# A change to a kernel

A Trainium2 kernel in raw Bass. Each change is traced through the code before it is run; then its result is given, and at the end why.

## The inputs

From the reference program:

~~~python
kernel_name = 'mk_adj_preln_d2_adj_512_130db9'
_drawn_inputs = setup_inputs
def setup_inputs(seed: int = 0):
    np.random.seed(seed)
    _w = jnp.asarray
    def _rec_inputs():
        import jax
        import jax.numpy as jnp
        _gk = jax.random.key(seed)
        x = 7.22e-05 + 1 * jax.random.normal(jax.random.fold_in(_gk, 1), (64, 256, 512), jnp.float32)
        _a = jax.random.bernoulli(jax.random.fold_in(_gk, 2), 0.125, (64, 256, 256))
        _a = jnp.logical_or(_a, jnp.swapaxes(_a, -1, -2))
        _a = jnp.logical_or(_a, jnp.eye(256, dtype=bool))
        _af = _a.astype(jnp.float32)
        _af = _af * jax.random.uniform(jax.random.fold_in(_gk, 3), (64, 256, 256), jnp.float32, 0.05, 1)
        adj = _af
        return x, adj
    x, adj = _rec_inputs()
    def _L0_gnn_setup():
        import jax, jax.numpy as jnp
        import numpy as np
        B, N, D = (8, 2048, 512)
        key = jax.random.key(seed)
        ks = jax.random.split(key, 8)
        scale = 0.5 / np.sqrt(D)
        x = jax.random.normal(ks[0], (B, N, D), dtype=jnp.float32)
        adj = jax.random.uniform(ks[1], (B, N, N), dtype=jnp.float32)
        Wq_w = jax.random.normal(ks[2], (D, D), dtype=jnp.float32) * scale
        Wk_w = jax.random.normal(ks[3], (D, D), dtype=jnp.float32) * scale
        Wv_w = jax.random.normal(ks[4], (D, D), dtype=jnp.float32) * scale
        Wq_b = jnp.zeros((D,), dtype=jnp.float32)
        Wk_b = jnp.zeros((D,), dtype=jnp.float32)
        Wv_b = jnp.zeros((D,), dtype=jnp.float32)
        return {'x': x, 'adj': adj, 'Wq_w': Wq_w, 'Wq_b': Wq_b, 'Wk_w': Wk_w, 'Wk_b': Wk_b, 'Wv_w': Wv_w, 'Wv_b': Wv_b}
    _L0_gnn_all = _L0_gnn_setup()
    _L0_gnn_in = {k: v for k, v in _L0_gnn_all.items() if k in ('Wq_w', 'Wq_b', 'Wk_w', 'Wk_b', 'Wv_w', 'Wv_b', )}
    del _L0_gnn_all
    def _L1_gnn_setup():
        import jax, jax.numpy as jnp
        import numpy as np
        EPS = 1e-06
        key = jax.random.key(seed)
        k1, k2, k3 = jax.random.split(key, 3)
        B, N, F, O = (8, 4096, 512, 512)
        x = jax.random.normal(k1, (B, N, F), dtype=jnp.float32)
        adj = jax.random.uniform(k2, (B, N, N), dtype=jnp.float32)
        W = jax.random.normal(k3, (O, 2 * F), dtype=jnp.float32) * (1.0 / np.sqrt(2 * F))
        return {'x': x, 'adj': adj, 'W': W}
    _L1_gnn_all = _L1_gnn_setup()
    _L1_gnn_in = {k: v for k, v in _L1_gnn_all.items() if k in ('W', )}
    del _L1_gnn_all
    return {
        "x": x,
        "adj": adj,
        "L0_gnn_Wq_w": _L0_gnn_in["Wq_w"],
        "L0_gnn_Wq_b": _L0_gnn_in["Wq_b"],
        "L0_gnn_Wk_w": _L0_gnn_in["Wk_w"],
        "L0_gnn_Wk_b": _L0_gnn_in["Wk_b"],
        "L0_gnn_Wv_w": _L0_gnn_in["Wv_w"],
        "L0_gnn_Wv_b": _L0_gnn_in["Wv_b"],
        "L1_gnn_W": _L1_gnn_in["W"],
    }
def setup_inputs(seed=0):
    import zlib
    import numpy as np
    out = dict(_drawn_inputs(seed))
    spreads = {'L0_gnn_Wq_b': (0.0, 0.1), 'L0_gnn_Wk_b': (0.0, 0.1), 'L0_gnn_Wv_b': (0.0, 0.1)}
    factors = {}
    for name, (base, spread) in spreads.items():
        noise = np.random.default_rng([zlib.crc32(name.encode()), seed]).standard_normal(out[name].shape)
        drawn = base * np.exp(spread * noise) if base else spread * noise
        out[name] = jnp.asarray(drawn.astype(out[name].dtype))
    for name, factor in factors.items():
        out[name] = (out[name] * factor).astype(out[name].dtype)
    return out
~~~

## The kernel

This version passes the check below. Parts that the changes do not touch are left out, as marked.

~~~python
from contextlib import ExitStack
import concourse.bass as bass
from concourse import mybir
F32 = mybir.dt.float32
F32R = mybir.dt.float32r
I32 = mybir.dt.int32
ALU = mybir.AluOpType
ACT = mybir.ActivationFunctionType
AX_X = mybir.AxisListType.X
P = 128
LN_EPS = 1e-5
DEG_EPS = 1e-6
Q = 32
A11, A12, S1, S3, S2, A22, S4 = range(1, 8)
B11, B21, T3, T1, T2, T4, B22 = range(1, 8)
PRODUCTS = (A11, A12, S1, S2, S3, A22, S4)
WEIGHTS = (B11, B21, T1, T2, T3, T4, B22)
ROUNDS = 2
PER_PAIR = len(PRODUCTS) * ROUNDS
X_BANK, Y_BANK, Z_BANK = (4, 2), (5, 6), (7, 3)
KP_BANK, V_BANK, SCORE_BANK = (5, 6, 2, 7), (3, 7, 0, 1), (0, 1)
AZ_BANK, AV_BANK, SUM_BANK = (1, 0, 4, 2), (3, 1, 0, 4), 7
LAST_AZ_BANK, LAST_AV_BANK, LAST_SUM_BANK = (1, 0, 7, 3), (5, 3, 7, 1), 6
TR_BANK = 6
def products_done(p, r):
    return ROUNDS * p + r + 1
def gnn_layers(nc, x, x_t, adj, adj_t, wq, bq, wk, bk, wv_t, bv, w1_t, out):
    graphs, nodes, dim = x.shape
    G = 2
    PAIRS = graphs // G
    NT = nodes // P
    T = G * NT
    DT = dim // P
    N = T * P
# ... lines 35 to 39 left out
    turned_d = nc.dram_tensor("turned_store", (2, G, P // Q, Q, P // Q, DT * NT * Q), F32, kind="Internal").ap()
    n_d = nc.dram_tensor("n_store", (2, P, DT, dim), F32, kind="Internal").ap()
    t_d = nc.dram_tensor("t_store", (2, P, DT, dim), F32, kind="Internal").ap()
    with ExitStack() as ctx:
        def sb(name, shape, dt=F32):
            return ctx.enter_context(nc.sbuf_tensor(name, shape, dt))
        def sem(name):
            return ctx.enter_context(nc.semaphore(name))
# ... lines 48 to 54 left out
        with nc.sbuf_tensor("g_full", [P, 2, 2, N], F32) as g_full:
# ... lines 56 to 65 left out
        at_h, at_l = sb("at_h", [P, T, nodes], F32R), sb("at_l", [P, T, nodes], F32R)
        x_in = sb("x_in", [P, T, dim])
        xb = sb("xb", [P, T, dim])
        x1 = sb("x1", [P, T, dim])
        h = sb("h", [P, T, dim])
        y = sb("y", [P, dim])
        adjT = sb("adjT", [P, T, nodes])
        with nc.sbuf_tensor("z_full", [P, ROUNDS, dim], F32) as z_full:
            z_sum = (z_full[:, 0], z_full[:, 1])
        sum_h, sum_l = sb("sum_h", [P, G, nodes], F32R), sb("sum_l", [P, G, nodes], F32R)
        w = sb("w", [P, G, NT, nodes])
        ha1 = tuple(w[:, r, :, :].rearrange("p t n -> p (t n)") for r in range(ROUNDS))
        adj_in = w[:, :, :, :].rearrange("p g t n -> p (g t) n")
        wb_parts = w[:, :, :, :].rearrange("p g t n -> p g (t n)")
        blocks = sb("blocks", [P, Q // 8, DT, NT, Q])
        turned = sb("turned", [P, G, P // Q, DT, NT, Q])
        adj_last = blocks[:, :, :, :, :].rearrange("p j c t b -> p (j c t b)").rearrange("p (t n) -> p t n", n=nodes)
        turned_w = turned[:, :, :, :, :, :].rearrange("p g i c t b -> p (g i c t b)").rearrange("p (t o) -> p t o", o=dim)
        wh_raw = (x1[:, 0:2, :], x1[:, 2:4, :])
# ... lines 85 to 104 left out
        bank = [ctx.enter_context(nc.psum_tensor(f"bank{b}", [P, 512], F32)) for b in range(8)]
# ... lines 106 to 116 left out
        mixed, mix_high, mix_split = sem("mixed"), sem("mix_high"), sem("mix_split")
# ... lines 118 to 133 left out
        combined, part_high, part_split = sem("combined"), sem("part_high"), sem("part_split")
        at_high, at_split = sem("at_high"), sem("at_split")
        kp_psum, kp_high, kp_split = sem("kp_psum"), sem("kp_high"), sem("kp_split")
        v_psum, v_high, v_split = sem("v_psum"), sem("v_high"), sem("v_split")
        p_psum, z_summed = sem("p_psum"), sem("z_summed")
        p0_copied, u2_copied, u3_copied = sem("p0_copied"), sem("u2_copied"), sem("u3_copied")
        ha1_done, ha0_done = sem("ha1_done"), sem("ha0_done")
        z_high, z_split = sem("z_high"), sem("z_split")
        score_psum, exp_done = sem("score_psum"), sem("exp_done")
        w_done, w_high, w_split, w_summed = sem("w_done"), sem("w_high"), sem("w_split"), sem("w_summed")
        sum_taken = sem("sum_taken")
        sum_high, sum_split = sem("sum_high"), sem("sum_split")
        sum_psum, sum_inv_done = sem("sum_psum"), sem("sum_inv_done")
        av_psum, x1_done = sem("av_psum"), sem("x1_done")
        az_psum, y_done, x2_done = sem("az_psum"), sem("y_done"), sem("x2_done")
        def steps(engine, first_step, step, last_step, final_step):
            first_step()
            step(1)
            with engine.Fori(2, PAIRS - 1) as i:
                step(i)
            last_step(PAIRS - 1)
            final_step(PAIRS)
        def is_first(i):
            return isinstance(i, int) and i == 1
        def turned_tile(t):
            return turned[:, t // NT, :, :, t % NT, :].rearrange("p i c b -> p c i b")
        def by_blocks(transposed, t):
            return transposed[:, :, t * P:(t + 1) * P].rearrange("p c (i b) -> p c i b", b=Q)
        def quarter(g, k):
            return turned[:, g, :, 2 * k:2 * k + 2, :, :].rearrange("p i c t b -> p i (c t) b")
        def is_last(j):
            return isinstance(j, int) and j == PAIRS - 1
        def staged(j):
            place = xb[:, 0, :] if is_last(j) else y[:, :]
            return place.rearrange("p (i k b) -> p i k b", i=P // Q, b=Q)
        def part_source(j, m):
            return {A11: quarter(0, 0), A12: quarter(0, 1), A22: quarter(1, 1), S3: quarter(1, 0)}.get(m, staged(j))
        def part_blocks(part):
            return part.rearrange("p (k i b) -> p i k b", i=P // Q, b=Q)
        def split_w(engine, i, g):
            engine.wait_ge(w_high, G * i + g + 1)
            engine.tensor_tensor(w_l[:, g], w[:, g], w_h[:, g].bitcast(F32), ALU.subtract).then_inc(w_split, 1)
            engine.wait_ge(w_split, G * i + g + 1)
            engine.tensor_tensor(w[:, g, 0, :], w[:, g, 0, :], w[:, g, 1, :], ALU.add).then_inc(w_summed, 1)
        block = ctx.enter_context(nc.Block())
        @block.sync
        def _(sp):
            def load_x(i):
                sp.dma_start(x_in[:, :, :], x_d[i]).then_inc(x_loaded, 16)
            def load_adjT(i):
                sp.dma_start(adjT[:, :, :], adjT_d[i]).then_inc(adjT_loaded, 16)
            def store_blocks(k, g, blocks_done, count, stored):
                sp.wait_ge(blocks_done, count)
                sp.dma_start(turned_d[k, g].rearrange("i a j n -> (i a) (j n)"),
                             blocks[:, :, :, :, :].rearrange("p j c t b -> p (j c t b)")).then_inc(stored[g], 16)
            def load_turned(k, g, moved):
                for jj in range(P // Q):
                    sp.dma_start(turned[jj * Q:(jj + 1) * Q, g].rearrange("a i c t b -> a i (c t b)"),
                                 turned_d[k, g, :, :, jj].rearrange("i a n -> a i n")).then_inc(moved[g], 16)
            def move_h(i):
                for g in range(G):
                    store_blocks(0, g, h_turned, T * (i - 1) + NT * (g + 1), h_stored)
                    sp.wait_ge(h_stored[g], 16 * i)
                    load_turned(0, g, h_moved)
            def move_g(j):
                for g in range(G):
                    store_blocks(1, g, g_turned, T * j + NT * (g + 1), g_stored)
                    sp.wait_ge(g_stored[g], 16 * (j + 1))
                    load_turned(1, g, g_moved)
            def store_t(k, done):
                sp.wait_ge(mix_split, done)
                sp.dma_start(t_d[0, :, 2 * k:2 * k + 2, :], at_w[0].bitcast(F32)).then_inc(t_stored, 16)
                sp.dma_start(t_d[1, :, 2 * k:2 * k + 2, :], at_w[1].bitcast(F32)).then_inc(t_stored, 16)
            def load_t(i):
                sp.wait_ge(kp_psum, DT * (i + 1))
                sp.dma_start(n_h[:, :, :].bitcast(F32), t_d[0]).then_inc(t_loaded, 16)
                sp.dma_start(n_l[:, :, :].bitcast(F32), t_d[1]).then_inc(t_loaded, 16)
            def load_n(j, p):
                half = slice(2 * (p - 2), 2 * (p - 1))
                sp.wait_ge(p_psum, PER_PAIR * j + products_done(p, 1))
                sp.dma_start(n_h[:, half, :].bitcast(F32), n_d[0, :, half, :]).then_inc(n_loaded, 16)
                sp.dma_start(n_l[:, half, :].bitcast(F32), n_d[1, :, half, :]).then_inc(n_loaded, 16)
            def load_adj(i):
                sp.wait_ge(sum_split, i + 1)
                sp.dma_start(adj_in, adj_d[i]).then_inc(adj_loaded, 16)
            def store_out(j, src):
                for t in range(T):
                    sp.wait_ge(x2_done, T * j + t + 1)
                    sp.dma_start(out_d[j, t], src[:, t, :]).then_inc(out_stored[t], 16)
# ... lines 223 to 226 left out
            sp.dma_start(bq_c[:, :], bq.rearrange("(t p) -> p t", p=P),
                         allow_slow_non_contiguous=True).then_inc(bias_loaded, 16)
            sp.dma_start(bk_c[:, :], bk.rearrange("(t p) -> p t", p=P),
                         allow_slow_non_contiguous=True).then_inc(bias_loaded, 16)
            load_x(0)
            sp.dma_start(bv_b[:, :], bv.rearrange("(a d) -> a d", a=1).to_broadcast([P, dim])).then_inc(bv_loaded, 16)
# ... lines 233 to 244 left out
            def first_step():
                move_h(1)
                store_t(0, T1)
                load_adj(0)
                store_t(1, T2)
                sp.wait_ge(at_split, 1)
                load_adjT(1)
# ... lines 252 to 271 left out
            def last_step(i):
                j = i - 1
                move_g(j)
                load_t(i)
                move_g(i)
                sp.dma_start(adj_last, adj_d[i]).then_inc(adj_loaded, 16)
                store_out(j, x1)
            def final_step(i):
                store_out(i - 1, x_in)
# ... lines 281 to 284 left out
        def _(pool):
# ... lines 286 to 293 left out
            def scale_and_shift(n, i, g):
                tiles = slice(NT * g, NT * g + NT)
                pool.wait_ge(moments_done[n], 2 * (G * i + g + 1))
                pool.tensor_tensor(rs[n][:, 0, tiles], var_eps[n][:, tiles], minus_half[:, :],
                                   ALU.pow).then_inc(rstd_done[n], 1)
                pool.wait_ge(rstd_done[n], 2 * (G * i + g) + 1)
                pool.tensor_tensor(half_rstd[n][:, tiles], rs[n][:, 0, tiles], minus_half[:, :],
                                   ALU.mult).then_inc(rstd_done[n], 1)
                pool.wait_ge(rstd_done[n], 2 * (G * i + g) + 2)
                pool.tensor_tensor(rs[n][:, 1, tiles], mean_sum[n][:, tiles], half_rstd[n][:, tiles],
                                   ALU.mult).then_inc(shift_done[n], 1)
            def add_bv(i, t):
                if t == 0:
                    pool.wait_ge(x_loaded, 16 * (i + 1))
                pool.tensor_tensor(xb[:, t, :], x_in[:, t, :], bv_b[:, :], ALU.add).then_inc(xb_done, 1)
            def low_hT(i, t):
                pool.wait_ge(hT_high, T * (i - 1) + t + 1)
                pool.tensor_tensor(by_blocks(hT_l, t), turned_tile(t), by_blocks(hT_h, t).bitcast(F32),
                                   ALU.subtract).then_inc(hT_split, 1)
            def low_part(j, m):
                pool.wait_ge(part_high, 7 * j + m)
                pool.tensor_tensor(part_blocks(part_l[m]), part_source(j, m), part_blocks(part_h[m]).bitcast(F32),
                                   ALU.subtract).then_inc(part_split, 1)
            def low_mix(m):
                hi, lo = at_w if m in (T1, T2) else (mix_h[m][:, :, :], mix_l[m][:, :, :])
                pool.wait_ge(mix_high, m)
                pool.tensor_tensor(lo, mix_raw[m], hi.bitcast(F32), ALU.subtract).then_inc(mix_split, 1)
            def mix(dst, a, b):
                pool.tensor_tensor(dst, a, b, ALU.subtract).then_inc(mixed, 1)
            def low_sum(i):
                pool.wait_ge(sum_high, i + 1)
                pool.tensor_tensor(sum_l[:, :, :], w[:, :, 0, :], sum_h[:, :, :].bitcast(F32),
                                   ALU.subtract).then_inc(sum_split, 1)
            def low_at(i):
                pool.wait_ge(at_high, i + 1)
                pool.tensor_tensor(at_l[:, :, :], adjT[:, :, :], at_h[:, :, :].bitcast(F32),
                                   ALU.subtract).then_inc(at_split, 1)
            def begin(i):
                for t in range(T):
                    pool.wait_ge(x1_done, T * (i - 1) + t + 1)
                    add_bv(i, t)
                    if t in (1, 2):
                        scale_and_shift(1, i - 1, t - 1)
# ... lines 337 to 342 left out
            def first_step():
# ... lines 344 to 348 left out
                mix(wb_parts, wh_raw[1], wh_raw[0])
                for g in range(G):
                    scale_and_shift(0, 1, g)
                low_mix(T3)
                pool.wait_ge(mixed, 1)
                mix(wh_raw[0], wh_raw[0], wz_raw[0])
                low_mix(T1)
                pool.wait_ge(mixed, 2)
                pool.wait_ge(b22_split, 1)
                low_sum(0)
                mix(wh_raw[1], wh_raw[1], wh_raw[0])
                pool.wait_ge(mixed, 3)
                mix(wz_raw[1], wz_raw[1], wh_raw[1])
                for t in range(NT):
                    low_hT(1, t)
                low_mix(T2)
                low_at(0)
            def step(i):
                j = i - 1
                begin(i)
                if is_first(i):
                    low_mix(T4)
                split_w(pool, i, 0)
                scale_and_shift(0, i + 1, 0)
                low_part(j, A11)
                low_part(j, A12)
                scale_and_shift(0, i + 1, 1)
                low_part(j, S1)
                low_part(j, S3)
                split_w(pool, i, 1)
                for m in (S2, A22, S4):
                    low_part(j, m)
                low_sum(i)
                for t in range(T):
                    low_hT(i + 1, t)
                low_at(i)
            def last_step(i):
                j = i - 1
                begin(i)
                split_w(pool, i, 0)
                low_part(j, A11)
                low_part(j, A12)
                split_w(pool, i, 1)
                low_sum(i)
                for m in (S1, S3, S2, A22):
                    low_part(j, m)
                scale_and_shift(1, i, 0)
                low_part(j, S4)
                scale_and_shift(1, i, 1)
            def final_step(i):
                j = i - 1
                low_part(j, A11)
                low_part(j, A12)
                for m in (S1, S3, S2, A22):
                    low_part(j, m)
                low_at(j)
                low_part(j, S4)
            steps(pool, first_step, step, last_step, final_step)
        @block.tensor
        def _(pe):
            def product(dst, terms, start=True, stop=True, more=False):
                for n, (lh, ll, rh, rl) in enumerate(terms):
                    first, last = start and n == 0, stop and n == len(terms) - 1
                    pe.matmul(dst, lh, rh, start=first, stop=False, skip_group_check=more)
                    pe.matmul(dst, lh, rl, start=False, stop=False, skip_group_check=more)
                    mm = pe.matmul(dst, ll, rh, start=False, stop=last, skip_group_check=more)
                return mm
            def turn_first(dt):
                if dt == 0:
                    pe.wait_ge(h_done[0], T)
                if dt >= 2:
                    pe.wait_ge(first_split, dt - 1)
                for t in range(T):
                    mm = pe.transpose(bank[TR_BANK + dt % 2][:, t * P:(t + 1) * P], h[:, t, dt * P:(dt + 1) * P], ident[:, :])
                mm.then_inc(first_psum, 1)
            for o in range(DT):
                pe.wait_ge(wqk_loaded[o], 32)
                for t in range(DT):
                    mm = pe.matmul(bank[t][:, :], xb[:, o, t * P:(t + 1) * P], x1[:, o, :],
                                   start=(o == 0), stop=(o == DT - 1))
                    if o == DT - 1:
                        mm.then_inc(setup_psum, 1)
            pe.wait_ge(ident_done, 1)
            turn_first(0)
# ... lines 433 to 435 left out
            ones_f = y[:, 0:P]
            pe.matmul(bank[5][:, :], ones_f, wb_parts[:, 0, :], start=True, stop=True).then_inc(setup_psum, 1)
            turn_first(2)
            turn_first(3)
            for t in range(DT):
                pe.matmul(bank[4][:, t:t + 1], wb_parts[:, 1, t * P:(t + 1) * P], ones_f[:, 0:1], start=True, stop=True)
            pe.matmul(bank[4][:, DT:DT + 1], ones_f, sums[:, 0:1], start=True, stop=True).then_inc(setup_psum, 1)
            pe.wait_ge(n_split, DT)
            def kp(i, dt):
                cols = slice(dt * P, (dt + 1) * P)
                product(bank[KP_BANK[dt]][:, :],
                        [(n_h[:, c, cols], n_l[:, c, cols], hT_h[:, c, :], hT_l[:, c, :]) for c in range(DT)]
                        ).then_inc(kp_psum, 1)
            def first_kp():
                pe.wait_ge(first_split, DT)
                pe.wait_ge(u_done, 1)
                for dt in range(DT):
                    kp(0, dt)
            def all_kp(i):
                pe.wait_ge(hT_split, T * i)
                if not is_first(i):
                    pe.wait_ge(n_loaded, 64 * (i - 1))
                kp(i, 0)
                kp(i, 1)
                if not is_first(i):
                    pe.wait_ge(y_done, T * (i - 1))
                kp(i, 2)
                pe.wait_ge(sum_inv_done, i)
                kp(i, 3)
            def scores(i, g):
                queries = slice(g * nodes, (g + 1) * nodes)
                for kt in range(NT):
# ... lines 468 to 476 left out
                    else:
                        mm = product(dst, terms)
                mm.then_inc(score_psum, 1)
            def v(i, t):
                if t >= 2:
                    pe.wait_ge(exp_done, NT * (G * i + t - 1))
                rows = slice(t * P, (t + 1) * P)
                product(bank[V_BANK[t]][:, :], [(hT_h[:, c, rows], hT_l[:, c, rows], wv_h[:, c, :], wv_l[:, c, :])
                                                for c in range(DT)]).then_inc(v_psum, 1)
            def sum_weights(i, dst):
                pe.wait_ge(sum_split, i + 1)
                every, all_ones = bank[dst][:, :], ones[:, 0:1].to_broadcast([P, P])
                pe.matmul(every, all_ones, sum_h[:, :, :].rearrange("p g n -> p (g n)"), start=True, stop=False)
                mm = pe.matmul(every, all_ones, sum_l[:, :, :].rearrange("p g n -> p (g n)"), start=False, stop=True)
                mm.then_inc(sum_psum, 1)
            def av(i, t, dst):
                g, qt = divmod(t, NT)
                if qt == 0:
                    pe.wait_ge(v_split, T * i + NT * (g + 1))
                    pe.wait_ge(w_split, G * i + g + 1)
                cols = slice(qt * P, (qt + 1) * P)
                product(bank[dst][:, :],
                        [(w_h[:, g, c, cols], w_l[:, g, c, cols], v_h[:, NT * g + c, :], v_l[:, NT * g + c, :])
                         for c in range(NT)]).then_inc(av_psum, 1)
            def strassen(j, p, r):
                part, weight = PRODUCTS[p], WEIGHTS[p]
                dst = {0: X_BANK, 1: Y_BANK, 2: Z_BANK, 3: X_BANK, 4: X_BANK, 5: X_BANK, 6: Z_BANK}[p][r]
                rows = [slice(c * ROUNDS * P + r * P, c * ROUNDS * P + (r + 1) * P) for c in range(2)]
                product(bank[dst][:, :],
                        [(part_h[part][:, rows[c]], part_l[part][:, rows[c]], mix_h[weight][:, c, :], mix_l[weight][:, c, :])
                         for c in range(2)], start=p < 3, more=p in (3, 4, 5, 6)).then_inc(p_psum, 1)
            def az(j, t, dst):
                g, it = divmod(t, NT)
                rows = slice(it * P, (it + 1) * P)
                product(bank[dst][:, :],
                        [(at_h[:, c, rows], at_l[:, c, rows], kz_h[:, c, :], kz_l[:, c, :])
                         for c in range(NT * g, NT * (g + 1))]).then_inc(az_psum, 1)
# ... lines 514 to 528 left out
            def layer0(i):
                j = i - 1
                all_kp(i)
                pe.wait_ge(x1_done, T * j + 1)
                v(i, 0)
                pe.wait_ge(x1_done, T * (j + 1))
                for g in range(G):
                    scores(i, g)
                for t in range(1, T):
                    v(i, t)
            def step(i):
                j = i - 1
                layer0(i)
                pe.wait_ge(part_split, 7 * j + A11)
                if is_first(i):
                    pe.wait_ge(mix_split, T2)
                    pe.wait_ge(b22_split, 1)
                strassen(j, 0, 0)
                strassen(j, 0, 1)
                pe.wait_ge(part_split, 7 * j + A12)
                strassen(j, 1, 0)
                strassen(j, 1, 1)
                pe.wait_ge(part_split, 7 * j + S1)
                pe.wait_ge(t_loaded, 32 * i)
                pe.wait_ge(v_split, T * i + 2)
                strassen(j, 2, 0)
                strassen(j, 2, 1)
                pe.wait_ge(part_split, 7 * j + S2)
                pe.wait_ge(p0_copied, ROUNDS * j + 1)
                strassen(j, 3, 0)
# ... lines 559 to 568 left out
                az(j, 1, AZ_BANK[1])
                pe.wait_ge(part_split, 7 * j + A22)
                if is_first(i):
                    pe.wait_ge(mix_split, T4)
                pe.wait_ge(u3_copied, ROUNDS * j + 1)
                strassen(j, 5, 0)
                pe.wait_ge(u3_copied, ROUNDS * j + 2)
                strassen(j, 5, 1)
                pe.wait_ge(part_split, 7 * j + S4)
                pe.wait_ge(ha1_done, ROUNDS * j + 1)
                strassen(j, 6, 0)
# ... lines 580 to 589 left out
                av(i, 1, AV_BANK[1])
                pe.wait_ge(y_done, T * j + 2)
                av(i, 2, AV_BANK[2])
                pe.wait_ge(y_done, T * j + 3)
                av(i, 3, AV_BANK[3])
            def last_step(i):
                j = i - 1
                layer0(i)
                av(i, 0, LAST_AV_BANK[0])
                sum_weights(i, LAST_SUM_BANK)
                for t in range(1, T):
                    av(i, t, LAST_AV_BANK[t])
                pe.wait_ge(part_split, 7 * j + A11)
                strassen(j, 0, 0)
                strassen(j, 0, 1)
                pe.wait_ge(part_split, 7 * j + A12)
                pe.wait_ge(x1_done, T * i + 1)
                strassen(j, 1, 0)
                pe.wait_ge(sum_inv_done, i + 1)
                strassen(j, 1, 1)
                pe.wait_ge(part_split, 7 * j + S1)
                pe.wait_ge(t_loaded, 32 * i)
                pe.wait_ge(x1_done, T * i + 3)
                strassen(j, 2, 0)
                strassen(j, 2, 1)
                pe.wait_ge(part_split, 7 * j + S2)
                pe.wait_ge(p0_copied, ROUNDS * j + 1)
                strassen(j, 3, 0)
# ... lines 618 to 627 left out
                az(j, 1, LAST_AZ_BANK[1])
                pe.wait_ge(part_split, 7 * j + A22)
                pe.wait_ge(u3_copied, ROUNDS * j + 1)
                strassen(j, 5, 0)
                pe.wait_ge(u3_copied, ROUNDS * j + 2)
                strassen(j, 5, 1)
                pe.wait_ge(part_split, 7 * j + S4)
                pe.wait_ge(ha1_done, ROUNDS * j + 1)
                strassen(j, 6, 0)
# ... lines 637 to 643 left out
            def final_step(i):
                j = i - 1
                pe.wait_ge(part_split, 7 * j + A11)
                strassen(j, 0, 0)
                strassen(j, 0, 1)
                pe.wait_ge(part_split, 7 * j + A12)
                strassen(j, 1, 0)
                strassen(j, 1, 1)
                pe.wait_ge(part_split, 7 * j + S1)
                pe.wait_ge(y_done, T * j - 1)
                strassen(j, 2, 0)
# ... lines 655 to 673 left out
                strassen(j, 5, 1)
                pe.wait_ge(part_split, 7 * j + S4)
                pe.wait_ge(ha1_done, ROUNDS * j + 1)
                strassen(j, 6, 0)
# ... lines 678 to 684 left out
        def _(act):
            def high(dst, src, full, count, done):
                act.wait_ge(full, count)
                nc.scalar.activation(dst, src, ACT.Copy).then_inc(done, 1)
            def relu_norm(n, src, i, t):
                if t % NT == 0:
                    act.wait_ge(shift_done[n], G * i + t // NT + 1)
                nc.scalar.activation(h[:, t, :], src[:, t, :], ACT.Relu, bias=rs[n][:, 1, t:t + 1],
                                     scale=rs[n][:, 0, t:t + 1]).then_inc(h_done[n], 1)
            def high_hT(i, t):
                if t % NT == 0:
                    act.wait_ge(h_moved[t // NT], 64 * i)
                nc.scalar.activation(by_blocks(hT_h, t), turned_tile(t), ACT.Copy).then_inc(hT_high, 1)
            def high_mix(m):
                dst = at_w[0] if m in (T1, T2) else mix_h[m][:, :, :]
                nc.scalar.activation(dst, mix_raw[m], ACT.Copy).then_inc(mix_high, 1)
            for t in range(T):
                relu_norm(0, x_in, 0, t)
# ... lines 703 to 710 left out
            def high_kp(i, dt):
                act.wait_ge(kp_psum, DT * i + dt + 1)
                nc.scalar.activation(kz_h[:, dt, :], bank[KP_BANK[dt]][:, :], ACT.Identity,
                                     bias=kp_bias[:, dt:dt + 1]).then_inc(kp_high, 1)
            def exp(i, g):
                act.wait_ge(score_psum, G * i + g + 1)
                for kt in range(NT):
                    nc.scalar.activation(w[:, g, kt, :], bank[SCORE_BANK[g]][:, kt * nodes:(kt + 1) * nodes], ACT.Exp,
                                         bias=key_bias[:, NT * g + kt:NT * g + kt + 1]).then_inc(exp_done, 1)
            def high_v(i, t):
                high(v_h[:, t, :], bank[V_BANK[t]][:, :], v_psum, T * i + t + 1, v_high)
            def high_w(i, g):
                act.wait_ge(w_done, G * i + g + 1)
                nc.scalar.activation(w_h[:, g], w[:, g], ACT.Copy).then_inc(w_high, 1)
            def high_sum(i):
                act.wait_ge(w_summed, G * (i + 1))
                nc.scalar.activation(sum_h[:, :, :], w[:, :, 0, :], ACT.Copy).then_inc(sum_high, 1)
            def high_part(j, m):
                nc.scalar.activation(part_blocks(part_h[m]), part_source(j, m), ACT.Copy).then_inc(part_high, 1)
            def copy_p0(j, r):
                act.wait_ge(p_psum, PER_PAIR * j + products_done(0, r))
                nc.scalar.activation(z_sum[r], bank[X_BANK[r]][:, :], ACT.Copy).then_inc(p0_copied, 1)
            def copy_u3(j, r):
                act.wait_ge(p_psum, PER_PAIR * j + products_done(4, r))
                nc.scalar.activation(ha1[r], bank[X_BANK[r]][:, :], ACT.Copy).then_inc(u3_copied, 1)
            def copy_u2(j, r):
                act.wait_ge(p_psum, PER_PAIR * j + products_done(3, r))
                nc.scalar.activation(u2[r], bank[X_BANK[r]][:, :], ACT.Copy).then_inc(u2_copied, 1)
            def high_z(j, t):
                g, r = divmod(t, NT)
                if g == 0:
                    high(kz_h[:, t, :], z_sum[r], z_summed, ROUNDS * j + r + 1, z_high)
                else:
                    high(kz_h[:, t, :], bank[X_BANK[r]][:, :], p_psum, PER_PAIR * j + products_done(5, r), z_high)
            def high_at(i):
                nc.scalar.activation(at_h[:, :, :], adjT[:, :, :], ACT.Copy).then_inc(at_high, 1)
            def first_step():
                act.wait_ge(bias_columns_done, 2)
# ... lines 749 to 760 left out
                high_v(0, 0)
                act.wait_ge(mixed, 2)
                high_mix(T1)
                act.wait_ge(mix_split, T3)
                for g in range(G):
                    exp(0, g)
                for g in range(G):
                    high_w(0, g)
                high_v(0, 1)
                high_sum(0)
                high_v(0, 2)
                high_v(0, 3)
                act.wait_ge(v_psum, T)
                for t in range(NT):
                    high_hT(1, t)
                act.wait_ge(mixed, 3)
                act.wait_ge(t_stored, 32)
                high_mix(T2)
                for t in range(NT, T):
# ... lines 780 to 783 left out
            def layer0(i):
                j = i - 1
                src = x1
                high_kp(i, 0)
                act.wait_ge(key_bias_done, T * (i + 1))
                relu_norm(1, src, j, 0)
                relu_norm(1, src, j, 1)
                high_kp(i, 1)
                relu_norm(1, src, j, 2)
                relu_norm(1, src, j, 3)
                high_kp(i, 2)
                high_kp(i, 3)
                if is_first(i):
                    act.wait_ge(mixed, 4)
                    high_mix(T4)
                high_v(i, 0)
                act.wait_ge(deg_done, 3 * j + 1)
                exp(i, 0)
                high_w(i, 0)
                if is_first(i):
                    act.wait_ge(mix_split, T4)
                else:
                    act.wait_ge(p_psum, PER_PAIR * j)
                    act.wait_ge(y_done, T * j - NT)
                act.wait_ge(g_moved[0], 64 * (j + 1))
                high_part(j, A11)
                high_part(j, A12)
                exp(i, 1)
                high_w(i, 1)
            def step(i):
# ... lines 814 to 825 left out
                relu_norm(0, x_in, i + 1, 2)
                relu_norm(0, x_in, i + 1, 3)
                high_v(i, 3)
                act.wait_ge(sum_psum, i)
                copy_p0(j, 0)
                copy_p0(j, 1)
                act.wait_ge(combined, 4 * j + 3)
                high_part(j, S2)
                high_part(j, A22)
                high_z(j, 0)
                high_z(j, 1)
                act.wait_ge(combined, 4 * j + 4)
                act.wait_ge(p_psum, PER_PAIR * j + products_done(0, 1))
                high_part(j, S4)
                copy_u2(j, 0)
                copy_u2(j, 1)
                act.wait_ge(z_split, T * j + NT)
                high_sum(i)
                act.wait_ge(sum_split, i + 1)
                copy_u3(j, 0)
                copy_u3(j, 1)
# ... lines 847 to 850 left out
                    high_hT(i + 1, t)
                act.wait_ge(adjT_loaded, 16 * (i + 1))
                act.wait_ge(az_psum, T * (j + 1))
                high_at(i)
            def last_step(i):
                j = i - 1
                layer0(i)
                high_v(i, 1)
                act.wait_ge(z_split, T * j)
                high_sum(i)
                high_v(i, 2)
                high_v(i, 3)
                act.wait_ge(combined, 4 * j + 1)
                high_part(j, S1)
                act.wait_ge(combined, 4 * j + 2)
                high_part(j, S3)
                act.wait_ge(combined, 4 * j + 3)
                high_part(j, S2)
                high_part(j, A22)
                act.wait_ge(sum_psum, i + 1)
                copy_p0(j, 0)
                copy_p0(j, 1)
# ... lines 873 to 881 left out
                copy_u2(j, 1)
                act.wait_ge(sum_split, i + 1)
                copy_u3(j, 0)
                copy_u3(j, 1)
# ... lines 886 to 919 left out
        def _(dve):
            def low(dst, src, high_part, high_done, count, done):
                dve.wait_ge(high_done, count)
                nc.vector.tensor_tensor(dst, src, high_part.bitcast(F32), ALU.subtract).then_inc(done, 1)
            def turn(t, done):
                nc.vector.transpose(blocks[:, :, :, t % NT, :].rearrange("p j c b -> p c j b"),
                                    h[:, t, :].rearrange("p (c j b) -> p c j b", c=DT, b=Q)).then_inc(done, 1)
            def turn_h(i, g):
                dve.wait_ge(h_done[0], T * i + NT * (g + 1))
                if g:
                    dve.wait_ge(h_stored[0], 16 * i)
                for t in range(NT * g, NT * (g + 1)):
                    turn(t, h_turned)
            def turn_g(j, g):
                dve.wait_ge(h_done[1], T * j + NT * (g + 1))
                if g:
                    dve.wait_ge(g_stored[0], 16 * (j + 1))
                for t in range(NT * g, NT * (g + 1)):
                    turn(t, g_turned)
            def tile_stats(n, src, t):
                nc.vector.bn_stats(stats[n][:, t, :], src[:, t, :]).then_inc(stats_done[n], 1)
            def moments(n, i, g):
                tiles = slice(NT * g, NT * g + NT)
                dve.wait_ge(stats_done[n], T * i + NT * (g + 1))
                nc.vector.tensor_tensor(mean_sum[n][:, tiles], stats[n][:, tiles, 1], stats[n][:, tiles, 4],
                                        ALU.add).then_inc(moments_done[n], 1)
                for t in range(NT * g, NT * g + NT):
                    nc.vector.bn_aggr(mean_var[n][:, t, :], stats[n][:, t, :]).then_inc(aggr_done[n], 1)
                dve.wait_ge(aggr_done[n], T * i + NT * (g + 1))
                nc.vector.tensor_scalar(var_eps[n][:, tiles], mean_var[n][:, tiles, 1], LN_EPS, None,
                                        ALU.add).then_inc(moments_done[n], 1)
            def layer0_stats(i, g):
                dve.wait_ge(x_loaded, 16 * (i + 1))
                for t in range(NT * g, NT * (g + 1)):
                    tile_stats(0, x_in, t)
                moments(0, i, g)
            def degrees(i):
                dve.wait_ge(adj_loaded, 16 * (i + 1))
                nc.vector.tensor_reduce(deg[:, :], adj_last if is_last(i) else adj_in, AX_X, ALU.add).then_inc(deg_done, 1)
                dve.wait_ge(deg_done, 3 * i + 1)
                nc.vector.tensor_scalar(deg[:, :], deg[:, :], DEG_EPS, None, ALU.max).then_inc(deg_done, 1)
                dve.wait_ge(deg_done, 3 * i + 2)
                nc.vector.reciprocal(deg_inv[:, :], deg[:, :]).then_inc(deg_done, 1)
            def key_bias_of(i, t, ahead=True):
                if t % NT == 0:
                    dve.wait_ge(h_done[0], T * i + t + NT)
                if ahead and t == 0:
                    dve.wait_ge(exp_done, T * i)
                nc.vector.tensor_tensor_reduce(h[:, t, :], h[:, t, :], u_b[:, :], 1.0, bqk[:, 0:1],
                                               ALU.mult, ALU.add, key_bias[:, t:t + 1]).then_inc(key_bias_done, 1)
# ... lines 970 to 998 left out
            def low_kp(i, dt):
                dve.wait_ge(kp_high, DT * i + dt + 1)
                nc.vector.scalar_tensor_tensor(out=kz_l[:, dt, :], in0=bank[KP_BANK[dt]][:, :],
                                               scalar=kp_bias[:, dt:dt + 1], in1=kz_h[:, dt, :].bitcast(F32),
                                               op0=ALU.add, op1=ALU.subtract).then_inc(kp_split, 1)
            def low_hT(i, t):
                dve.wait_ge(hT_high, T * (i - 1) + t + 1)
                nc.vector.tensor_tensor(by_blocks(hT_l, t), turned_tile(t), by_blocks(hT_h, t).bitcast(F32),
                                        ALU.subtract).then_inc(hT_split, 1)
            def weigh(i, g):
                if g == 0:
                    dve.wait_ge(adjT_loaded, 16 * (i + 1))
                dve.wait_ge(exp_done, T * i + NT * (g + 1))
                nc.vector.tensor_tensor(w[:, g], w[:, g], adjT[:, NT * g:NT * (g + 1), :], ALU.mult).then_inc(w_done, 1)
            def low_v(i, t):
                low(v_l[:, t, :], bank[V_BANK[t]][:, :], v_h[:, t, :], v_high, T * i + t + 1, v_split)
            def combine(dst, a, b, op):
                nc.vector.tensor_tensor(dst, a, b, op).then_inc(combined, 1)
            def combine_s1(j):
                dve.wait_ge(g_moved[1], 64 * (j + 1))
                combine(staged(j), quarter(1, 0), quarter(1, 1), ALU.add)
            def combine_s3(j):
                dve.wait_ge(combined, 4 * j + 1)
                combine(quarter(1, 0), quarter(0, 0), quarter(1, 0), ALU.subtract)
            def combine_s2(j):
                dve.wait_ge(part_split, 7 * j + S1)
                combine(staged(j), staged(j), quarter(0, 0), ALU.subtract)
            def combine_s4(j):
                dve.wait_ge(part_split, 7 * j + S2)
                combine(staged(j), quarter(0, 1), staged(j), ALU.subtract)
            def sum_z(j, r):
                dve.wait_ge(p_psum, PER_PAIR * j + products_done(1, r))
                dve.wait_ge(p0_copied, ROUNDS * j + r + 1)
                nc.vector.tensor_tensor(z_sum[r], bank[Y_BANK[r]][:, :], z_sum[r], ALU.add).then_inc(z_summed, 1)
            def low_z(j, t):
                g, r = divmod(t, NT)
                low(kz_l[:, t, :], z_sum[r] if g == 0 else bank[X_BANK[r]][:, :], kz_h[:, t, :], z_high, T * j + t + 1, z_split)
            def sum_ha1(j, r):
                dve.wait_ge(u3_copied, ROUNDS * j + r + 1)
                nc.vector.tensor_tensor(ha1[r], bank[Z_BANK[r]][:, :], ha1[r], ALU.add).then_inc(ha1_done, 1)
            def sum_ha0(j, r):
                dve.wait_ge(p_psum, PER_PAIR * j + products_done(6, r))
                dve.wait_ge(u2_copied, ROUNDS * j + r + 1)
                nc.vector.tensor_tensor(u2[r], bank[Z_BANK[r]][:, :], u2[r], ALU.add).then_inc(ha0_done, 1)
            def layer1_result(j, t, az_bank, place):
# ... lines 1044 to 1054 left out
                nc.vector.scalar_tensor_tensor(out=place[:, t, :], in0=y[:, :], scalar=0.0, in1=place[:, t, :],
                                               op0=ALU.max, op1=ALU.add).then_inc(x2_done, 1)
            def layer0_result(i, t, av_bank, dst, free=None):
                dve.wait_ge(xb_done, T * i + t + 1)
                dve.wait_ge(av_psum, T * i + t + 1)
                if free is not None:
                    dve.wait_ge(out_stored[t], free)
                nc.vector.scalar_tensor_tensor(out=dst[:, t, :], in0=bank[av_bank][:, :],
                                               scalar=sum_inv[:, t:t + 1], in1=xb[:, t, :],
                                               op0=ALU.mult, op1=ALU.add).then_inc(x1_done, 1)
            def layer1_stats(i, t, src):
                dve.wait_ge(x1_done, T * i + t + 1)
                tile_stats(1, src, t)
            def sum_inverses(i, sum_bank, key_biases):
# ... lines 1069 to 1075 left out
                dve.wait_ge(sum_taken, 2 * i + 1)
                nc.vector.tensor_reduce(sums[:, :], own, AX_X, ALU.add).then_inc(sum_taken, 1)
                dve.wait_ge(sum_taken, 2 * i + 2)
                nc.vector.reciprocal(sum_inv[:, :], sums[:, :]).then_inc(sum_inv_done, 1)
                dve.wait_ge(sum_inv_done, i + 1)
            def finish_layer0(i, av_banks, dst, free):
                layer0_result(i, 0, av_banks[0], dst, free)
                layer1_stats(i, 0, dst)
                layer0_result(i, 1, av_banks[1], dst, free)
                layer0_result(i, 2, av_banks[2], dst, free)
                layer1_stats(i, 1, dst)
                moments(1, i, 0)
                layer0_result(i, 3, av_banks[3], dst, free)
                layer1_stats(i, 2, dst)
                layer1_stats(i, 3, dst)
                moments(1, i, 1)
            def first_step():
# ... lines 1093 to 1099 left out
                low_kp(0, 3)
                turn_h(1, 0)
                low(mix_l[B22][:, :, :], mix_raw[B22], mix_h[B22][:, :, :], b22_high, 1, b22_split)
                low_v(0, 0)
                turn_h(1, 1)
                for g in range(G):
                    weigh(0, g)
                for g in range(G):
                    split_w(dve, 0, g)
                low_v(0, 1)
                low_v(0, 2)
                key_bias_of(1, 0)
                low_v(0, 3)
                key_bias_of(1, 1)
                sum_inverses(0, SUM_BANK, T + 1)
                low_hT(1, 2)
                low_hT(1, 3)
                key_bias_of(1, 2)
                key_bias_of(1, 3)
                dve.wait_ge(mixed, 4)
                dve.wait_ge(mix_split, T2)
                finish_layer0(0, AV_BANK, x1, None)
            def layer0(i):
                j = i - 1
                low_kp(i, 0)
                degrees(j)
                low_kp(i, 1)
                dve.wait_ge(h_stored[1], 16 * i)
                dve.wait_ge(hT_split, T * i)
                turn_g(j, 0)
                low_kp(i, 2)
                low_kp(i, 3)
                turn_g(j, 1)
                low_v(i, 0)
                weigh(i, 0)
            def step(i):
# ... lines 1136 to 1154 left out
                combine_s4(j)
                dve.wait_ge(part_split, 7 * j + A22)
                turn_h(i + 1, 1)
                key_bias_of(i + 1, 0)
# ... lines 1159 to 1232 left out
_OUT = (64, 256, 512)
def kernel(**inputs):
# ... lines 1235 to 1246 left out
    args = [nc.dram_tensor(name, a.shape, F32, kind="ExternalInput").ap() for name, a in arrays.items()]
    out = nc.dram_tensor("out", _OUT, F32, kind="ExternalOutput").ap()
# ... lines 1249 to 1252 left out
~~~

## The check

Each version is built for the chip and then run in the instruction-level simulator with its race detector on. The run must end, and the outputs must be finite and agree with the reference within bounds. A version can fail by a data race, a semaphore race, a deadlock, NaN or inf, wrong values, a read of memory that it has not written, or a refusal by the build. The simulator fills memory that was never written with NaN and refuses most reads of bytes that still belong to an earlier tile. The race detector takes semaphore waits and drains, with what follows from them, as order. Queue order serves between TensorE's matmuls and transposes, except in the row-tile case below; on another engine it does not order a compute instruction's write after an earlier compute instruction's read, whatever the distance. It also counts as data races, when nothing orders them, two engines on one PSUM bank and 32-partition quadrant, reads included; two matmuls from different row tiles of one tiling mode into one bank and quadrant; and two Pool instructions in which different Q7 cores both read or both write the same 16 partitions, the cores being counted from each operand's start partition. A wait on an engine's compute instruction covers its earlier compute instructions. Most reads of SBUF or PSUM bytes last written under another tensor's name are refused, padding included.

## Change 1, to the kernel above

~~~diff
--- before.py
+++ after.py
@@ -72,7 +72,8 @@
         adjT = sb("adjT", [P, T, nodes])
         with nc.sbuf_tensor("z_full", [P, ROUNDS, dim], F32) as z_full:
             z_sum = (z_full[:, 0], z_full[:, 1])
-        sum_h, sum_l = sb("sum_h", [P, G, nodes], F32R), sb("sum_l", [P, G, nodes], F32R)
+        sum_parts, z_space = sb("sum_parts", [P, G, nodes], F32R), sb("z_space", [P, dim])
+        HALF = P // 2
         w = sb("w", [P, G, NT, nodes])
         ha1 = tuple(w[:, r, :, :].rearrange("p t n -> p (t n)") for r in range(ROUNDS))
         adj_in = w[:, :, :, :].rearrange("p g t n -> p (g t) n")
@@ -142,6 +143,7 @@
         score_psum, exp_done = sem("score_psum"), sem("exp_done")
         w_done, w_high, w_split, w_summed = sem("w_done"), sem("w_high"), sem("w_split"), sem("w_summed")
         sum_taken = sem("sum_taken")
+        sum_moved, sum_folded = sem("sum_moved"), sem("sum_folded")
         sum_high, sum_split = sem("sum_high"), sem("sum_split")
         sum_psum, sum_inv_done = sem("sum_psum"), sem("sum_inv_done")
         av_psum, x1_done = sem("av_psum"), sem("x1_done")
@@ -175,6 +177,10 @@
             engine.tensor_tensor(w_l[:, g], w[:, g], w_h[:, g].bitcast(F32), ALU.subtract).then_inc(w_split, 1)
             engine.wait_ge(w_split, G * i + g + 1)
             engine.tensor_tensor(w[:, g, 0, :], w[:, g, 0, :], w[:, g, 1, :], ALU.add).then_inc(w_summed, 1)
+        def fold_sums(engine, i):
+            engine.wait_ge(sum_moved, i + 1)
+            engine.tensor_tensor(w[0:HALF, :, 0, :], w[0:HALF, :, 0, :], w[0:HALF, :, 1, :],
+                                 ALU.add).then_inc(sum_folded, 1)
         block = ctx.enter_context(nc.Block())
         @block.sync
         def _(sp):
@@ -322,8 +328,9 @@
                 pool.tensor_tensor(dst, a, b, ALU.subtract).then_inc(mixed, 1)
             def low_sum(i):
                 pool.wait_ge(sum_high, i + 1)
-                pool.tensor_tensor(sum_l[:, :, :], w[:, :, 0, :], sum_h[:, :, :].bitcast(F32),
+                pool.tensor_tensor(sum_parts[HALF:P, :, :], w[0:HALF, :, 0, :], sum_parts[0:HALF, :, :].bitcast(F32),
                                    ALU.subtract).then_inc(sum_split, 1)
+                pool.wait_ge(sum_split, i + 1)
             def low_at(i):
                 pool.wait_ge(at_high, i + 1)
                 pool.tensor_tensor(at_l[:, :, :], adjT[:, :, :], at_h[:, :, :].bitcast(F32),
@@ -376,8 +383,10 @@
                 low_part(j, S1)
                 low_part(j, S3)
                 split_w(pool, i, 1)
-                for m in (S2, A22, S4):
-                    low_part(j, m)
+                low_part(j, S2)
+                low_part(j, A22)
+                fold_sums(pool, i)
+                low_part(j, S4)
                 low_sum(i)
                 for t in range(T):
                     low_hT(i + 1, t)
@@ -389,6 +398,7 @@
                 low_part(j, A11)
                 low_part(j, A12)
                 split_w(pool, i, 1)
+                fold_sums(pool, i)
                 low_sum(i)
                 for m in (S1, S3, S2, A22):
                     low_part(j, m)
@@ -486,8 +496,7 @@
             def sum_weights(i, dst):
                 pe.wait_ge(sum_split, i + 1)
                 every, all_ones = bank[dst][:, :], ones[:, 0:1].to_broadcast([P, P])
-                pe.matmul(every, all_ones, sum_h[:, :, :].rearrange("p g n -> p (g n)"), start=True, stop=False)
-                mm = pe.matmul(every, all_ones, sum_l[:, :, :].rearrange("p g n -> p (g n)"), start=False, stop=True)
+                mm = pe.matmul(every, all_ones, sum_parts[:, :, :].rearrange("p g n -> p (g n)"), start=True, stop=True)
                 mm.then_inc(sum_psum, 1)
             def av(i, t, dst):
                 g, qt = divmod(t, NT)
@@ -596,9 +605,10 @@
                 j = i - 1
                 layer0(i)
                 av(i, 0, LAST_AV_BANK[0])
+                av(i, 1, LAST_AV_BANK[1])
                 sum_weights(i, LAST_SUM_BANK)
-                for t in range(1, T):
-                    av(i, t, LAST_AV_BANK[t])
+                av(i, 2, LAST_AV_BANK[2])
+                av(i, 3, LAST_AV_BANK[3])
                 pe.wait_ge(part_split, 7 * j + A11)
                 strassen(j, 0, 0)
                 strassen(j, 0, 1)
@@ -723,8 +733,11 @@
                 act.wait_ge(w_done, G * i + g + 1)
                 nc.scalar.activation(w_h[:, g], w[:, g], ACT.Copy).then_inc(w_high, 1)
             def high_sum(i):
+                act.wait_ge(sum_folded, i + 1)
+                nc.scalar.activation(sum_parts[0:HALF, :, :], w[0:HALF, :, 0, :], ACT.Copy).then_inc(sum_high, 1)
+            def move_sum(i):
                 act.wait_ge(w_summed, G * (i + 1))
-                nc.scalar.activation(sum_h[:, :, :], w[:, :, 0, :], ACT.Copy).then_inc(sum_high, 1)
+                nc.scalar.activation(w[0:HALF, :, 1, :], w[HALF:P, :, 0, :], ACT.Copy).then_inc(sum_moved, 1)
             def high_part(j, m):
                 nc.scalar.activation(part_blocks(part_h[m]), part_source(j, m), ACT.Copy).then_inc(part_high, 1)
             def copy_p0(j, r):
@@ -767,6 +780,7 @@
                 for g in range(G):
                     high_w(0, g)
                 high_v(0, 1)
+                move_sum(0)
                 high_sum(0)
                 high_v(0, 2)
                 high_v(0, 3)
@@ -832,6 +846,7 @@
                 act.wait_ge(combined, 4 * j + 3)
                 high_part(j, S2)
                 high_part(j, A22)
+                move_sum(i)
                 high_z(j, 0)
                 high_z(j, 1)
                 act.wait_ge(combined, 4 * j + 4)
@@ -857,9 +872,10 @@
                 layer0(i)
                 high_v(i, 1)
                 act.wait_ge(z_split, T * j)
-                high_sum(i)
+                move_sum(i)
                 high_v(i, 2)
                 high_v(i, 3)
+                high_sum(i)
                 act.wait_ge(combined, 4 * j + 1)
                 high_part(j, S1)
                 act.wait_ge(combined, 4 * j + 2)
@@ -1106,6 +1122,7 @@
                     weigh(0, g)
                 for g in range(G):
                     split_w(dve, 0, g)
+                fold_sums(dve, 0)
                 low_v(0, 1)
                 low_v(0, 2)
                 key_bias_of(1, 0)
~~~

### Trace

1. Hunks in order.
- Allocation: `sum_h`, `sum_l` give way to `sum_parts` (F32R, [128, 2, 256]) and `z_space` ([128, 512] F32); `HALF` = 64.
- New semaphores `sum_moved`, `sum_folded`.
- `fold_sums`: waits `sum_moved`, adds `w[0:64, :, 1, :]` into `w[0:64, :, 0, :]`.
- Pool `low_sum`: writes `sum_parts[64:128]` from `w[0:64, :, 0]` and `sum_parts[0:64]`, then waits on its own `sum_split`.
- Pool `step`, `last_step`: `fold_sums(pool, i)` inserted.
- PE `sum_weights`: one matmul; `last_step` moves it after `av(i, 1)`.
- ACT `high_sum` waits `sum_folded`, writes `sum_parts[0:64]`; `move_sum` copies `w[64:128, :, 0]` to `w[0:64, :, 1]`.
- ACT `first_step`, `step`, `last_step`: `move_sum` added; `last_step` moves `high_sum` later.
- DVE `first_step`: `fold_sums(dve, 0)`.

2. Space and aliasing. Two tensors of 2048 bytes per partition replace two of 2048 bytes, so no address moves. `z_full` (4096 bytes) is freed on leaving its `with`, and the next allocations follow it: `z_sum[0]` falls on `sum_parts` and `z_sum[1]` on `z_space`, if both are laid in the order written. `z_space` has no printed read, so no name check arises there.

3. Are `sum_parts` bytes owned by that name at each read? `copy_p0` writes them as `z_full`. `high_sum` then rewrites partitions 0–63, which `low_sum` reads after `sum_high`. `low_sum` rewrites 64–127, and PE reads all 128 after `pe.wait_ge(sum_split, i + 1)`. Both halves cover G·256 columns, so the full 2048 bytes are renamed on every partition.

4. Overwriting `z_sum[0]`. In ACT `step`, `act.wait_ge(z_split, T * j + NT)` still precedes `high_sum(i)`: for j = 0 the value 2 covers `low_z(0, 0)` and `low_z(0, 1)`. Pool's write follows through `sum_high`. In `last_step` (i = 31, j = 30) `z_split >= 120` precedes both moved calls. The reverse direction, `copy_p0` after PE's read, is held by `sum_psum >= i` in `step` and `sum_psum >= 32` in `last_step`, which comes after the moved `high_sum(31)`.

5. Values. After `split_w`, `w[p, g, 0]` is the sum of both key tiles. The fold gives `s[p] + s[p + 64]` on p < 64. `sum_parts[0:64]` holds its rounded part and `sum_parts[64:128]` the remainder, and the all-ones matmul over K = 128 adds both. The total is the sum over all 256 keys, in [128, 512] fp32, one bank.

6. Semaphore counts. `sum_moved` and `sum_folded` each rise once per pair: pair 0 in the `first_step`s (wait 1), pair 1 in `step(1)` (wait 2), pair 15 in the loop (wait 16), pair 31 in `last_step` (wait 32). Can increments from DVE (pair 0) and Pool (later pairs) on `sum_folded` be confused? Pool's fold for pair 1 needs `sum_moved >= 2`, and ACT issues `move_sum(1)` only after passing `sum_folded >= 1` in `high_sum(0)`. The order is fixed.

7. `move_sum` writes `w[0:64, :, 1]`. Earlier readers: `high_w` (ACT), the subtract and the add in `split_w`. `act.wait_ge(w_summed, G * (i + 1))` covers both adds; each add followed the `w_split` wait, and the subtract followed `w_high`. The ACT read of `high_w` is thus ordered by a chain of waits, not by its queue. Input starts at partition 64 and output at 0; the Trainium skill, page "SBUF — State Buffer", says an operand is a start address with one channel count per instruction, and both operands here span 64 partitions from dim 0.

8. `fold_sums` rewrites `w[0:64, :, 0]`, last written by `split_w`'s add on the same engine. The wait on `sum_moved` carries `w_summed`, so that write is ordered. `move_sum` reads partitions 64–127 only. Both inputs start at partition 0, so the DVE instance has no cross-quadrant pair.

9. Later writers of `w`. `copy_u3` follows `act.wait_ge(sum_split, i + 1)`, and `load_adj` follows `sp.wait_ge(sum_split, i + 1)`. That count implies `sum_high`, `sum_folded` and `sum_moved`, so every new access to `w` is behind it.

10. Pool cores. The Trainium skill, page "GPSIMD Engine Reference", warns that consecutive Pool instructions are no barrier between Q7 cores. In `low_sum`, cores 0–3 read partitions 0–63 and write 64–127 of `sum_parts`. Do other cores touch partitions 64–127 in an unordered Pool instruction? After it: the new `pool.wait_ge(sum_split, i + 1)` holds every later Pool instruction. Before it, in `step`: the neighbour is `low_part(j, S4)`, where cores 4–7 write partitions 64–127 of `part_l[S4]`. `low_sum` waits only `sum_high`; `high_sum(i)` follows `high_part(j, S4)`, `copy_u2` (p_psum product 3, implying `part_split >= 7j + S2`), `z_split` and `sum_folded`. `sum_folded` covers Pool up to the fold, which includes `low_part(j, A22)` but not `low_part(j, S4)`.

11. So `low_part(0, S4)` and `low_sum(1)` have no printed wait between them. They write different tensors, hence different bytes, unless `part_l[S4]` aliases `sum_parts`; `part_l` is allocated after or apart from `z_full` in lines left out. The check's rule speaks of two Pool instructions where different cores "both write the same 16 partitions", with cores counted from each operand's start partition. It names partitions, not bytes. Partitions 64–79 are written by core 0 in `low_sum` and core 4 in `low_part`. The trailing `sum_split` wait guards no byte that Pool itself touches next, which fits a rule applied per partition; the leading side has no such guard for S4.

12. Could `z_split >= T*j + NT` imply `part_split >= 7j + S4`? It follows `high_z(j, 1)`, issued before `high_part(j, S4)` on ACT, so nothing on ACT makes it depend on `low_part(j, S4)`; on DVE the position of `low_z` is in lines left out, and the printed DVE waits on `part_split` reach only S1, S2 and A22. Nothing printed closes the pair. In `first_step`, `low_sum(0)` follows `low_mix(T1)`, which writes all 128 partitions; `high_sum(0)` follows only `mix_split >= T3`, which is counted before T1's increment, so this pair is open too and comes earlier. In `last_step` the fold directly precedes `low_sum`, and `sum_high` covers it.

13. Deadlock. In `step`, `move_sum(i)` needs Pool's `split_w(i, 1)`, which needs `high_w(i, 1)` and parts S1, S3, all earlier on ACT. The fold needs `move_sum`, issued before `high_part(j, S4)`. In `last_step`, `high_v(31, 2..3)` need only PE's `layer0`. No cycle appears.

14. PE reorder. `sum_weights` writes bank 6 (`KP_BANK[1]`) later than before; `av(31, 1)` writes bank 3 earlier, after `av(31, 0)`'s `v_split >= 126`, which covers `low_v(31, 0)` reading `V_BANK[0]` = 3. Closed.

15. Weighing. Counts, values, names and banks hold. The open item is the shifted Pool write in `low_sum`, unordered with the preceding full-width Pool write: `low_mix(T1)` first, then `low_part(j, S4)` on every middle trip. A data race under the Q7 rule is expected; the version would pass only if that rule required overlapping bytes.

Verdict before the run: it fails with a data race (chance of passing: 42 in 100).

### Result

The version failed with a data race.

~~~text
RaceCondition: Serialization hazard (Pool instruction with Q7 core 4 writing SBUF partitions 64-79 then Pool instruction with Q7 core 0 writing SBUF partitions 64-79): the earlier instruction is Pool instruction #33 and engine Pool is only synchronized with Pool instructions through #32 when the current instruction issues; two Q7 cores both reading, or both writing, the same 16 SBUF partitions at the same time can corrupt data and hang the Pool engine (seen on trn2 hardware). Make the Pool engine wait for the earlier instruction's completion before it issues the current one.
Earlier instruction:
I-373 :  PL TensorTensor wait:S[mix_high]>=4 out=[dt.float32r@at_l_set:[[1024, 128], [1, 1024]]] in=[dt.float32@x1_set:[[2048, 128], [1, 1024]], dt.float32@at_h_set:[[1024, 128], [1, 1024]]] op=AluOpType.subtract  update:S[mix_split]++1
Current instruction:
I-377 :  PL TensorTensor wait:S[sum_high]>=1 out=[dt.float32r@sum_parts_set+32768:[[512, 64], [1, 512]]] in=[dt.float32@w_set:[[1024, 64], [512, 2], [1, 256]], dt.float32@sum_parts_set:[[512, 64], [1, 512]]] op=AluOpType.subtract  update:S[sum_split]++1
~~~

## Why change 1 failed

Another version passed the same check. Against the failing version:

~~~diff
--- before.py
+++ after.py
@@ -362,6 +362,7 @@
                 low_mix(T1)
                 pool.wait_ge(mixed, 2)
                 pool.wait_ge(b22_split, 1)
+                pool.wait_ge(mix_split, T1)
                 low_sum(0)
                 mix(wh_raw[1], wh_raw[1], wh_raw[0])
                 pool.wait_ge(mixed, 3)
@@ -387,6 +388,7 @@
                 low_part(j, A22)
                 fold_sums(pool, i)
                 low_part(j, S4)
+                pool.wait_ge(part_split, 7 * j + S4)
                 low_sum(i)
                 for t in range(T):
                     low_hT(i + 1, t)
~~~

The new `low_sum` writes `sum_parts[HALF:P, :, :]` from inputs that start at partition 0. The message counts I-377 as core 0 writing partitions 64-79. I-373 is `low_mix(T1)`, which waits on `mix_high >= 4` (T1 = 4) and writes `at_l` on all 128 partitions, with core 4 on 64-79.

Between the two, Pool waits on `mixed >= 2`, `b22_split` and `sum_high >= 1`. `mixed >= 2` covers the `mix` just before I-373 (#32). `sum_high` follows ACT's `mix_split >= T3`, and T3 = 3, while I-373 raises that count to 4. So #33 is unordered.

The check's statement and the message give the rule: different Q7 cores writing the same 16 partitions need a wait, even across different tensors. In the kernel before the change `low_sum` used partitions 0-127 for every operand, so each core kept its own partitions.

`pool.wait_ge(mix_split, T1)` cures this pair by waiting for I-373 to complete. `pool.wait_ge(part_split, 7 * j + S4)` does the same for `low_part(j, S4)`; that pair was not reported separately.

The message says this case can corrupt data and hang Pool, as seen on trn2.

The trace in hindsight. Step 12 decided it: it named `low_mix(T1)` before `low_sum(0)`, with `mix_split >= T3` (3) short of T1's count (4), as the earlier pair. The result settles the doubt of steps 11 and 15: the rule goes by partitions, since `at_l` and `sum_parts` are different tensors. The second fault, `low_part(j, S4)` before `low_sum(i)`, is closed in the passing version by the `part_split` wait; its failure alone is not run. Step 2 assumed the allocation order. Steps 11 and 12 rested on left-out lines for `part_l` and for the place of `low_z`.

To carry over. When a Pool instruction's operand starts at a partition other than 0, check at every call site that a wait or an explicit drain orders it with the Pool instructions both before and after it in which a different Q7 core, counted from each operand's start partition, writes the same 16 partitions that it writes, or reads the same 16 that it reads, whatever tensor they touch.
